# A change to a kernel

A Trainium2 kernel in raw Bass. Each change is traced through the code before it is run; then its result is given, and at the end why.

## The inputs

From the reference program:

~~~python
kernel_name = 'mk_xattn_seq_d1_seqx_r8_5d478d'
_drawn_inputs = setup_inputs
def setup_inputs(seed: int=0):
    np.random.seed(seed)
    _w = jnp.asarray
    def _rec_inputs():
        import jax
        import jax.numpy as jnp
        _rk = jax.random.key(seed)
        x = -0.0002928 + 1 * jax.random.normal(jax.random.fold_in(_rk, 1), (1, 1024, 128), jnp.float32)
        _lenS = 1024 - jax.random.randint(jax.random.fold_in(_rk, 7), (1,), 0, max(1, 1024 // 4) + 1, jnp.int32)
        _lenS2 = 6404 - jax.random.randint(jax.random.fold_in(_rk, 8), (1,), 0, max(1, 6404 // 4) + 1, jnp.int32)
        _ctx_1024P = jax.random.normal(jax.random.fold_in(_rk, 11), (1, 16, 128), jnp.float32)
        _ctx_1024c = jax.random.dirichlet(jax.random.fold_in(_rk, 511), 0.3 * jnp.ones((16,), jnp.float32), (1, 6404))
        _ctx_1024t = jnp.einsum('bsk,bkd->bsd', _ctx_1024c, _ctx_1024P)
        _ctx_1024t = _ctx_1024t * jax.lax.rsqrt(jnp.mean(jnp.square(_ctx_1024t)) + 1e-12) * 0.953939
        ctx_1024 = -1.39393e-06 + 0.999914 * (_ctx_1024t + 0.3 * jax.random.normal(jax.random.fold_in(_rk, 611), (1, 6404, 128), jnp.float32))
        return (x, ctx_1024)
    x, ctx_1024 = _rec_inputs()
    def _L0_xattn_setup():
        import jax, jax.numpy as jnp
        import numpy as np
        N_HEADS, D_MODEL, D_K, D_V = (16, 128, 64, 64)
        B, S = (2, 256)
        key = jax.random.key(seed)
        k = jax.random.split(key, 7)
        s = 1.0 / np.sqrt(D_MODEL)
        return {'input_Q': jax.random.normal(k[0], (B, S, D_MODEL), jnp.float32), 'input_K': jax.random.normal(k[1], (B, S, D_MODEL), jnp.float32), 'input_V': jax.random.normal(k[2], (B, S, D_MODEL), jnp.float32), 'W_Q': jax.random.normal(k[3], (D_MODEL, N_HEADS * D_K), jnp.float32) * s, 'W_K': jax.random.normal(k[4], (D_MODEL, N_HEADS * D_K), jnp.float32) * s, 'W_V': jax.random.normal(k[5], (D_MODEL, N_HEADS * D_V), jnp.float32) * s, 'W_O': jax.random.normal(k[6], (N_HEADS * D_V, D_MODEL), jnp.float32) * s}
    _L0_xattn_all = _L0_xattn_setup()
    _L0_xattn_in = {k: v for k, v in _L0_xattn_all.items() if k in ('W_Q', 'W_K', 'W_V', 'W_O')}
    del _L0_xattn_all
    return {'x': x, 'ctx_1024': ctx_1024, 'L0_xattn_W_Q': _L0_xattn_in['W_Q'], 'L0_xattn_W_K': _L0_xattn_in['W_K'], 'L0_xattn_W_V': _L0_xattn_in['W_V'], 'L0_xattn_W_O': _L0_xattn_in['W_O']}
def setup_inputs(seed=0):
    import zlib
    import numpy as np
    out = dict(_drawn_inputs(seed))
    spreads = {}
    factors = {}
    for name, (base, spread) in spreads.items():
        noise = np.random.default_rng([zlib.crc32(name.encode()), seed]).standard_normal(out[name].shape)
        drawn = base * np.exp(spread * noise) if base else spread * noise
        out[name] = jnp.asarray(drawn.astype(out[name].dtype))
    for name, factor in factors.items():
        out[name] = (out[name] * factor).astype(out[name].dtype)
    return out
~~~

## The kernel

This version passes the check below. Parts that the changes do not touch are left out, as marked.

~~~python
import concourse.bass as bass
from concourse import mybir
from contextlib import ExitStack
F32 = mybir.dt.float32
F32R = mybir.dt.float32r
I32 = mybir.dt.int32
ALU = mybir.AluOpType
ACT = mybir.ActivationFunctionType
AX = mybir.AxisListType
def cross_attention_kernel(nc: bass.Bass, xT: bass.AP, x: bass.AP, ctxT: bass.AP, w_q: bass.AP,
                           w_k: bass.AP, w_v: bass.AP, w_o: bass.AP, out: bass.AP):
    D, NQ = xT.shape
    NK = ctxT.shape[1]
    HD = w_q.shape[1]
    DH = 64
    PAIRS = HD // (2 * DH)
    SCALE = float(DH) ** -0.5
    P = 128
    QH = 512
    NQH = NQ // QH
    QT = NQ // P
    CHUNKS = -(-NK // P)
    LAST_KEYS = NK - (CHUNKS - 1) * P
    BLOCK = 4
    BK = BLOCK * P
    FULL_BLOCKS = NK // BK
    TAIL_KEYS = NK - FULL_BLOCKS * BK
    TAIL_COLS = (CHUNKS - FULL_BLOCKS * BLOCK) * P
    RING = 3
    TAIL_SLOT = RING
    RING_COLS = RING * BK + TAIL_COLS
    LOOP_STEPS = RING * BLOCK
    LOOPS = FULL_BLOCKS // RING - 1
    FIRST_STRAIGHT = 1 + LOOPS * LOOP_STEPS
    assert CHUNKS % RING == 0 and FULL_BLOCKS % RING == 0 and PAIRS % 2 == 0
    EPS = 1e-5
    SUM_MOST, SUM_LEAST = 1e20, 1e-20
    Q_STEPS = [FIRST_STRAIGHT, FIRST_STRAIGHT + 1, FIRST_STRAIGHT + 2, FIRST_STRAIGHT + 4]
    K_NEXT_STEP = BLOCK * FULL_BLOCKS
    INV_PIECES = 4
    INV_STEPS = [FIRST_STRAIGHT + 5, FIRST_STRAIGHT + 6, FIRST_STRAIGHT + 8, FIRST_STRAIGHT + 9]
    LIMIT_STEPS = [FIRST_STRAIGHT + 10, FIRST_STRAIGHT + 12]
    def slot_of(b):
        return TAIL_SLOT if b == FULL_BLOCKS else b % RING
    def straight_uses(last):
        uses = []
        for c in range(CHUNKS):
            if c % BLOCK == 0 and c // BLOCK < FULL_BLOCKS:
                uses.append((c, ("k", c // BLOCK + 1)))
            if not last and c in Q_STEPS:
                uses.append((c, ("q", Q_STEPS.index(c))))
            if not last and c == K_NEXT_STEP:
                uses.append((c, ("k", 0)))
        return uses
    PRO_USES = 5
    PAIR_USES = len(straight_uses(False))
    NEXT_STEP_USE = {last: {c: (n, w) for n, (c, w) in enumerate(straight_uses(last))} for last in (False, True)}
    ctx = ExitStack()
    with ctx:
        def sb(name, shape, dt=F32):
            return ctx.enter_context(nc.sbuf_tensor(name, shape, dt))
        def pb(name, shape):
            return ctx.enter_context(nc.psum_tensor(name, shape, F32))
        def sem(name):
            return ctx.enter_context(nc.semaphore(name))
# ... lines 66 to 70 left out
        wv_sb = sb("wv_sb", [P, 2, 2 * DH])
        ctx_ring = sb("ctx_ring", [P, RING_COLS])
        k_parts = sb("k_parts", [P, 2, RING_COLS], F32R)
        q_parts = sb("q_parts", [P, 2, 2, 2, NQ], F32R)
        probs = sb("probs", [P, max(RING * 2 * NQ, CHUNKS * P)])
        v_ring = sb("v_ring", [P, RING, 2 * DH])
        sums = sb("sums", [P, 2, 2, NQ])
        o_raw = sb("o_raw", [P, NQ])
        inv_sum = sb("inv_sum", [P, NQ])
# ... lines 80 to 104 left out
        p_view = probs[:, 0:RING * 2 * NQ].rearrange("p (s h q) -> p s h q", s=RING, h=2)
        s_ps = pb("s_ps", [P, 2, NQ])
        o_ps = pb("o_ps", [P, NQ])
        kq_ps = pb("kq_ps", [P, QH])
        v_ps = pb("v_ps", [P, QH])
# ... lines 110 to 112 left out
        w_loaded = [sem(f"w_loaded{i}") for i in range(2)]
        ctx_loaded = [sem(f"ctx_loaded{i}") for i in range(RING + 1)]
        consts_ready = sem("consts_ready")
        kq_proj_done = sem("kq_proj_done")
        kq_high_ready = sem("kq_high_ready")
        kq_split = sem("kq_split")
        v_proj_done = sem("v_proj_done")
        v_ready = sem("v_ready")
        scores_ready = sem("scores_ready")
        probs_ready = sem("probs_ready")
        sums_done = sem("sums_done")
        pv_done = sem("pv_done")
        o_raw_ready = sem("o_raw_ready")
# ... lines 126 to 157 left out
        PV_CREDIT, SUM_CREDIT = RING, 2 * RING
        def use(pair, n):
            return PRO_USES + PAIR_USES * pair + n + 1
        def k_use(b, last):
            return [n for n, (_, w) in enumerate(straight_uses(last)) if w == ("k", b)][0]
        def run_pairs(eng, body):
            body(0, 0, True, False)
            with eng.Fori(0, PAIRS // 2 - 1) as i:
                for parity in (1, 0):
                    body(2 * i + (1 if parity else 2), parity, False, False)
            body(PAIRS - 1, 1, False, True)
        def run_steps(eng, step):
            step(0, 0, False)
            with eng.Fori(0, LOOPS) as j:
                for k in range(1, 1 + LOOP_STEPS):
                    step(LOOP_STEPS * j + k, k, True)
            for c in range(FIRST_STRAIGHT, CHUNKS):
                step(c, c, False)
        def cols_of(k, looped):
            b = k // BLOCK
            s = b % RING if looped else slot_of(b)
            return s * BK + (k % BLOCK) * P
        G_CHUNKS_TAIL = CHUNKS - FULL_BLOCKS * BLOCK
        G_BLOCKS = FULL_BLOCKS + 1
        G_TAKES = G_BLOCKS + CHUNKS
        def g_loops(eng, per_pair, per_tile, per_head):
            with eng.Fori(0, PAIRS) as pair:
                per_pair(pair)
                with eng.Fori(0, QT) as t:
                    per_tile(pair, t)
                    for head in range(2):
                        per_head(pair, t, head, 2 * QT * pair + 2 * t + head)
        def g_blocks(eng, body):
            with eng.Fori(0, FULL_BLOCKS) as b:
                body(b, 0)
            body(FULL_BLOCKS, TAIL_SLOT)
        def g_nothing(*_):
            pass
        def if_general(eng, program):
            eng.wait_ge(choice_ready, 1)
            chosen = eng.value_load(use_general[0:1, 0:1], min_val=0, max_val=1)
            with eng.If(chosen > 0):
                program()
        block = ctx.enter_context(nc.Block())
        @block.sync
        def _(sp):
            def load_w(pair, parity):
                cols = bass.ds(pair * 2 * DH, 2 * DH)
                src_q = w_q[:, cols].rearrange("p (h n) -> p h n", h=2)
                for copy in range(2):
                    sp.dma_start(wq_dup[:, parity, :, copy, :], src_q).then_inc(w_loaded[parity], 16)
                sp.dma_start(wk_sb[:, parity, :], w_k[:, cols]).then_inc(w_loaded[parity], 16)
                sp.dma_start(wv_sb[:, parity, :], w_v[:, cols]).then_inc(w_loaded[parity], 16)
            def load_ctx(b, s):
                n = TAIL_KEYS if s == TAIL_SLOT else BK
                sp.dma_start(ctx_ring[:, s * BK:s * BK + n],
                             ctxT[:, bass.ds(b * BK, n)]).then_inc(ctx_loaded[s], 16)
            load_w(0, 0)
            sp.dma_start(xT_sb[:, :], xT).then_inc(x_loaded, 16)
            for b in range(RING):
                load_ctx(b, b)
            load_w(1, 1)
            load_ctx(FULL_BLOCKS, TAIL_SLOT)
            sp.dma_start(x_sb[:, :, :], x.rearrange("(t p) d -> p t d", p=P)).then_inc(xres_loaded, 16)
            sp.dma_start(wo_sb[:, :, :], w_o.rearrange("(t p) d -> p t d", p=P)).then_inc(xres_loaded, 16)
            def rest_of_pair(pair, loop_eng):
                with loop_eng.Fori(1, FULL_BLOCKS // RING) as j:
                    for s in range(RING):
                        sp.wait_ge(v_proj_done, CHUNKS * pair + BLOCK * RING * j + (BLOCK * (s - RING) + BLOCK))
                        load_ctx(RING * j + s, s)
            rest_of_pair(0, sp)
            with sp.Fori(0, PAIRS // 2 - 1) as i:
                for parity in (1, 0):
                    pair = 2 * i + (1 if parity else 2)
                    for b in range(RING):
                        sp.wait_ge(v_proj_done, CHUNKS * pair - CHUNKS + BLOCK * (b + FULL_BLOCKS - RING + 1))
                        load_ctx(b, b)
                    sp.wait_ge(v_proj_done, CHUNKS * pair)
                    load_w(pair + 1, 1 - parity)
                    load_ctx(FULL_BLOCKS, TAIL_SLOT)
                    rest_of_pair(pair, sp)
            for b in range(RING):
                sp.wait_ge(v_proj_done, CHUNKS * (PAIRS - 2) + BLOCK * (b + FULL_BLOCKS - RING + 1))
                load_ctx(b, b)
            sp.wait_ge(v_proj_done, CHUNKS * (PAIRS - 1))
            load_ctx(FULL_BLOCKS, TAIL_SLOT)
            rest_of_pair(PAIRS - 1, sp)
            def general():
                def load_weights(pair):
                    sp.wait_ge(g_taken, G_TAKES * 2 * QT * pair + 1)
                    for n, w in enumerate((w_q, w_k, w_v)):
                        sp.dma_start(g_w[:, n, :], w[:, bass.ds(pair * 2 * DH, 2 * DH)]).then_inc(g_w_loaded, 16)
                def load_blocks(pair, t, head, n):
                    for taken, step in ((0, 1), (G_BLOCKS, BLOCK)):
                        with sp.Fori(0, FULL_BLOCKS) as b:
                            sp.wait_ge(g_taken, G_TAKES * n + b * step + taken + 1)
                            sp.dma_start(ctx_ring[:, 0:BK], ctxT[:, bass.ds(b * BK, BK)]).then_inc(g_ctx_loaded, 16)
                g_loops(sp, load_weights, g_nothing, load_blocks)
# ... lines 256 to 279 left out
        def _(pe):
            pe.sem_inc(pv_done, PV_CREDIT)
            def project_k(b_slot, parity, uses_before, first_use=False):
                n = TAIL_COLS if b_slot == TAIL_SLOT else BK
                pe.wait_ge(kq_split, uses_before)
                nc.tensor.matmul(kq_ps[:, 0:n], wk_sb[:, parity, :], ctx_ring[:, b_slot * BK:b_slot * BK + n],
                                 start=True, stop=True).then_inc(kq_proj_done, 1)
            def project_q(n, parity, uses_before):
                head, h = n // NQH, n % NQH
                if uses_before is not None:
                    pe.wait_ge(kq_split, uses_before)
                nc.tensor.matmul(kq_ps[:, :], wq_dup[:, parity, head, :, :].rearrange("p c n -> p (c n)"),
                                 xT_sb[:, h * QH:(h + 1) * QH], start=True, stop=True).then_inc(kq_proj_done, 1)
            def project_v(cols, parity, before):
                if before is not None:
                    pe.wait_ge(v_ready, before)
                nc.tensor.matmul(v_ps[:, 0:2 * DH], ctx_ring[:, cols:cols + P], wv_sb[:, parity, :],
                                 start=True, stop=True).then_inc(v_proj_done, 1)
            def scores(cols, parity, exps_before):
                for head in range(2):
                    if exps_before is not None:
                        pe.wait_ge(probs_ready, exps_before + head + 1)
                    for h in range(NQH):
                        q = slice(h * QH, (h + 1) * QH)
                        for part in range(2):
                            last = nc.tensor.matmul(s_ps[:, head, q], k_parts[:, head, cols:cols + P],
                                                    q_parts[:, parity, head, part, q],
                                                    start=(part == 0), stop=(part == 1))
                    last.then_inc(scores_ready, 1)
            def pv(p_slot, start, stop):
                for h in range(NQH):
                    q = slice(h * QH, (h + 1) * QH)
                    for head in range(2):
                        rows = slice(head * DH, (head + 1) * DH)
                        last = nc.tensor.matmul(o_ps[rows, q], v_ring[:, p_slot, rows], p_view[:, p_slot, head, q],
                                                start=start, stop=stop)
                last.then_inc(pv_done, 1)
            pe.wait_ge(w_loaded[0], 64)
            pe.wait_ge(x_loaded, 16)
            for n in range(4):
                project_q(n, 0, n if n else None)
            pe.wait_ge(ctx_loaded[0], 16)
            project_k(0, 0, 4)
            project_v(0, 0, None)
            pe.wait_ge(kq_split, PRO_USES)
            scores(0, 0, None)
            def pair_body(pair, parity, first, last):
                step_uses = NEXT_STEP_USE[last]
                g0 = CHUNKS * pair
                if not first:
                    pe.wait_ge(den_taken, NQH * pair)
                def step(c, k, looped):
                    following = k + 1
                    at_end = not looped and following == CHUNKS
                    g = g0 + c
                    if at_end:
                        if not last:
                            pe.wait_ge(kq_split, use(pair, PAIR_USES - 1))
                            scores(0, 1 - parity, 2 * g)
                    else:
                        if following % BLOCK == 0:
                            if looped:
                                pe.wait_ge(kq_split, use(pair, 0) + (c - k) // BLOCK + (k + 1) // BLOCK - 1)
                            else:
                                pe.wait_ge(kq_split, use(pair, k_use(following // BLOCK, last)))
                        scores(cols_of(following, looped), parity, 2 * g)
                    if looped and k % BLOCK == 0:
                        s = (k // BLOCK + 1) % RING
                        loops_before = (c - k) // LOOP_STEPS
                        pe.wait_ge(ctx_loaded[s], (loops_before + (k // BLOCK + 1) // RING + 1
                                                   + pair * (FULL_BLOCKS // RING)) * 16)
                        project_k(s, parity, use(pair, 0) + (c - k) // BLOCK + k // BLOCK - 1)
                    if not looped and c in step_uses:
                        n, (what, b) = step_uses[c]
                        if what == "q":
                            if b == 0:
                                pe.wait_ge(w_loaded[1 - parity], w_need(pair, parity, first))
                            project_q(b, 1 - parity, use(pair, n) - 1)
                        elif b == 0:
                            pe.wait_ge(ctx_loaded[0], (pair + 1) * (16 * (FULL_BLOCKS // RING)) + 16)
                            project_k(0, 1 - parity, use(pair, n) - 1)
                        else:
                            s = slot_of(b)
                            if s == TAIL_SLOT:
                                if first:
                                    pe.wait_ge(consts_ready, 2)
                                pe.wait_ge(ctx_loaded[s], pair * 16 + 16)
                            else:
                                pe.wait_ge(ctx_loaded[s], pair * (16 * (FULL_BLOCKS // RING)) + 16 * (b // RING + 1))
                            project_k(s, parity, use(pair, n) - 1)
                    if at_end:
                        if not last:
                            project_v(0, 1 - parity, g + 1)
                    else:
                        project_v(cols_of(following, looped), parity, g + 1)
                    if not looped and k == 0 and not first:
                        pe.wait_ge(o_raw_ready, NQH * pair)
                    pe.wait_ge(v_ready, g + 1)
                    if at_end and last:
                        pe.wait_ge(probs_ready, 2 * g + 2)
                    pv(k % RING, not looped and k == 0, at_end)
                run_steps(pe, step)
                pe.wait_ge(sums_done, 2 * (g0 + CHUNKS) + SUM_CREDIT)
                if first:
                    pe.wait_ge(consts_ready, 2)
                for h in range(NQH):
                    if h == 0:
                        pe.wait_ge(kq_split, use(pair, len(straight_uses(last)) - 1))
                    else:
                        pe.wait_ge(v_ready, g0 + CHUNKS + (0 if last else 1))
                    for head in range(2):
                        rows = slice(head * DH, (head + 1) * DH)
                        last_mm = nc.tensor.matmul(den_ps[h][rows, :], ones[:, :],
                                                   sums[:, parity, head, h * QH:(h + 1) * QH], start=True, stop=True)
                    last_mm.then_inc(den_done, 1)
            def w_need(pair, parity, first):
                return 64 if first else 32 * pair + (32 + 64 if parity else 64)
            run_pairs(pe, pair_body)
            pe.wait_ge(exact_ready, 1)
            nc.tensor.matmul(s_ps[0:1, 0, 0:1], exact[:, :], ones[:, 0:1], start=True, stop=True).then_inc(exact_counted, 1)
            def general():
                pe.wait_ge(identity_ready, 2)
                def queries(pair, t):
                    pe.wait_ge(g_w_loaded, 48 * pair + 48)
                    pe.wait_ge(g_taken, G_TAKES * 2 * QT * pair + G_TAKES * 2 * t + 1)
                    nc.tensor.matmul(kq_ps[:, 0:P], g_w[:, 0, :], xT_sb[:, bass.ds(t * P, P)],
                                     start=True, stop=True).then_inc(g_q_done, 1)
# ... lines 407 to 448 left out
        def _(act):
            def high_k(slot):
                n = TAIL_COLS if slot == TAIL_SLOT else BK
                cols = slice(slot * BK, slot * BK + n)
                nc.scalar.activation(k_parts[0:DH, 0, cols], kq_ps[0:DH, 0:n], ACT.Copy)
                nc.scalar.activation(k_parts[DH:P, 1, cols], kq_ps[DH:P, 0:n], ACT.Copy).then_inc(kq_high_ready, 1)
            def high_q(n, parity):
                head, h = n // NQH, n % NQH
                nc.scalar.activation(q_parts[:, parity, head, 0, h * QH:(h + 1) * QH], kq_ps[:, :],
                                     ACT.Copy).then_inc(kq_high_ready, 1)
            def exps(g, p_slot):
                act.wait_ge(pv_done, g + (PV_CREDIT - RING + 1))
                act.wait_ge(sums_done, 2 * g + (SUM_CREDIT - 2 * RING + 2))
                for head in range(2):
                    act.wait_ge(scores_ready, 2 * g + head + 1)
                    nc.scalar.activation(p_view[:, p_slot, head, :], s_ps[:, head, :], ACT.Exp,
                                         scale=SCALE).then_inc(probs_ready, 1)
            for n in range(4):
                act.wait_ge(kq_proj_done, n + 1)
                high_q(n, 0)
            act.wait_ge(kq_proj_done, PRO_USES)
            high_k(0)
            exps(0, 0)
            def pair_body(pair, parity, first, last):
                g0 = CHUNKS * pair
                step_uses = NEXT_STEP_USE[last]
                def step(c, k, looped):
                    at_end = not looped and k + 1 == CHUNKS
                    if not (at_end and last):
                        exps(g0 + c + 1, (k + 1) % RING)
                    if looped and k % BLOCK == 0:
                        act.wait_ge(kq_proj_done, use(pair, 0) + (c - k) // BLOCK + k // BLOCK)
                        high_k((k // BLOCK + 1) % RING)
                    if not looped and c in step_uses:
                        n, (what, b) = step_uses[c]
                        act.wait_ge(kq_proj_done, use(pair, n))
                        if what == "q":
                            high_q(b, 1 - parity)
                        else:
                            high_k(slot_of(b))
                run_steps(act, step)
                act.wait_ge(pv_done, g0 + CHUNKS + PV_CREDIT)
                for h in range(NQH):
                    if not first:
                        act.wait_ge(norm_done, NQH * (pair - 1) + h + 1)
                    nc.scalar.activation(o_raw[:, h * QH:(h + 1) * QH], o_ps[:, h * QH:(h + 1) * QH],
                                         ACT.Copy).then_inc(o_raw_ready, 1)
            run_pairs(act, pair_body)
            def general():
                def head_of_tile(pair, t, head, n):
                    def copy_k(b, slot):
                        cols = TAIL_COLS if slot == TAIL_SLOT else BK
                        act.wait_ge(g_k_done, G_BLOCKS * n + b + 1)
                        nc.scalar.activation(g_k[:, 0:cols], kq_ps[:, 0:cols], ACT.Copy).then_inc(g_k_ready, 1)
                    g_blocks(act, copy_k)
                    act.wait_ge(g_row_step, 5 * n + 2)
                    nc.scalar.activation(g_row[:, 0:NK], g_row[:, 0:NK], ACT.Exp, bias=g_bias[:, 0:1], scale=SCALE,
                                         accum_out=g_sum[:, 0:1]).then_inc(g_exp_done, 1)
                    def copy_vp(b, slot):
                        for m in range(G_CHUNKS_TAIL if slot == TAIL_SLOT else BLOCK):
                            act.wait_ge(g_vp_done, CHUNKS * n + BLOCK * b + m + 1)
                            nc.scalar.activation(g_v[:, :], v_ps[:, 0:2 * DH], ACT.Copy)
                            nc.scalar.activation(g_pT[:, :], kq_ps[:, 0:P], ACT.Copy).then_inc(g_vp_ready, 1)
                    g_blocks(act, copy_vp)
                g_loops(act, g_nothing, g_nothing, head_of_tile)
# ... lines 514 to 517 left out
        def _(dve):
            dve.sem_inc(sums_done, SUM_CREDIT)
            def low_k(slot):
                n = TAIL_COLS if slot == TAIL_SLOT else BK
                cols = slice(slot * BK, slot * BK + n)
                nc.vector.tensor_tensor(out=k_parts[DH:P, 0, cols], in0=kq_ps[0:DH, 0:n],
                                        in1=k_parts[0:DH, 0, cols].bitcast(F32), op=ALU.subtract)
                nc.vector.tensor_tensor(out=k_parts[0:DH, 1, cols], in0=kq_ps[DH:P, 0:n],
                                        in1=k_parts[DH:P, 1, cols].bitcast(F32), op=ALU.subtract).then_inc(kq_split, 1)
            def low_q(n, parity):
                head, h = n // NQH, n % NQH
                q = slice(h * QH, (h + 1) * QH)
                nc.vector.tensor_tensor(out=q_parts[:, parity, head, 1, q], in0=kq_ps[:, :],
                                        in1=q_parts[:, parity, head, 0, q].bitcast(F32),
                                        op=ALU.subtract).then_inc(kq_split, 1)
            def take_v(g, slot):
                dve.wait_ge(v_proj_done, g + 1)
                dve.wait_ge(pv_done, g + (PV_CREDIT - RING + 1))
                nc.vector.tensor_copy(v_ring[:, slot, :], v_ps[:, 0:2 * DH]).then_inc(v_ready, 1)
            def add_sums(g, p_slot, parity, new, rows):
                for head in range(2):
                    dve.wait_ge(probs_ready, 2 * g + head + 1)
                    if new:
                        nc.vector.tensor_copy(sums[:, parity, head, :], p_view[:, p_slot, head, :]).then_inc(sums_done, 1)
                    else:
                        dve.wait_ge(sums_done, 2 * g + head + (SUM_CREDIT - 1))
                        nc.vector.tensor_tensor(out=sums[0:rows, parity, head, :], in0=sums[0:rows, parity, head, :],
                                                in1=p_view[0:rows, p_slot, head, :], op=ALU.add).then_inc(sums_done, 1)
            def invert_sums(pair, n):
                w = NQ // INV_PIECES
                dve.wait_ge(den_taken, NQH * pair + n * NQH // INV_PIECES + 1)
                nc.vector.reciprocal(inv_sum[:, n * w:(n + 1) * w], inv_sum[:, n * w:(n + 1) * w]).then_inc(inv_ready, 1)
            def find_limit(pair, n):
                dve.wait_ge(inv_ready, INV_PIECES * pair + INV_PIECES)
                nc.vector.tensor_reduce(out=limits[:, n, bass.ds(pair, 1)], in_=inv_sum[:, :], axis=AX.X,
                                        op=(ALU.max, ALU.min)[n]).then_inc(limits_done, 1)
            for n in range(4):
                dve.wait_ge(kq_high_ready, n + 1)
                low_q(n, 0)
            dve.wait_ge(kq_high_ready, PRO_USES)
            low_k(0)
            take_v(0, 0)
            add_sums(0, 0, 0, True, P)
            def pair_body(pair, parity, first, last):
                g0 = CHUNKS * pair
                step_uses = NEXT_STEP_USE[last]
                def step(c, k, looped):
                    at_end = not looped and k + 1 == CHUNKS
                    g = g0 + c + 1
                    if not (at_end and last):
                        take_v(g, (k + 1) % RING)
                        if at_end:
                            add_sums(g, 0, 1 - parity, True, P)
                        else:
                            add_sums(g, (k + 1) % RING, parity, False,
                                     LAST_KEYS if not looped and k + 2 == CHUNKS else P)
                    if looped and k % BLOCK == 0:
                        dve.wait_ge(kq_high_ready, use(pair, 0) + (c - k) // BLOCK + k // BLOCK)
                        low_k((k // BLOCK + 1) % RING)
                    if not looped and c in step_uses:
                        n, (what, b) = step_uses[c]
                        dve.wait_ge(kq_high_ready, use(pair, n))
                        if what == "q":
                            low_q(b, 1 - parity)
                        else:
                            low_k(slot_of(b))
                    if not first and not looped and c in INV_STEPS:
                        invert_sums(pair - 1, INV_STEPS.index(c))
                    if not first and not looped and c in LIMIT_STEPS:
                        find_limit(pair - 1, LIMIT_STEPS.index(c))
                run_steps(dve, step)
                for h in range(NQH):
                    dve.wait_ge(den_done, NQH * pair + h + 1)
                    if not first:
                        dve.wait_ge(norm_done, NQH * (pair - 1) + h + 1)
                        dve.wait_ge(limits_done, 2 * pair)
                    nc.vector.tensor_copy(inv_sum[:, h * QH:(h + 1) * QH], den_ps[h][:, :]).then_inc(den_taken, 1)
                if last:
                    for n in range(INV_PIECES):
                        invert_sums(pair, n)
                    for n in range(2):
                        find_limit(pair, n)
# ... lines 600 to 618 left out
                def queries(pair, t):
                    dve.wait_ge(g_q_done, QT * pair + t + 1)
                    nc.vector.tensor_copy(g_q[:, :], kq_ps[:, 0:P]).then_inc(g_q_ready, 1)
                def head_of_tile(pair, t, head, n):
                    rows = slice(head * DH, (head + 1) * DH)
                    def take_scores(b, slot):
                        cols = TAIL_KEYS if slot == TAIL_SLOT else BK
                        dve.wait_ge(g_s_done, G_BLOCKS * n + b + 1)
                        nc.vector.tensor_copy(g_row[:, bass.ds(b * BK, cols)], s_ps[:, 0, 0:cols]).then_inc(g_taken, 1)
# ... lines 628 to 677 left out
def kernel(**inputs):
# ... lines 679 to 694 left out
    args = [nc.dram_tensor(n, a.shape, mb.dt.from_np(a.dtype), kind="ExternalInput").ap() for n, a in arrays.items()]
    out = nc.dram_tensor("out_0", x.shape, mb.dt.from_np(x.dtype), kind="ExternalOutput").ap()
# ... lines 697 to 700 left out
~~~

## The check

Each version is built for the chip and then run in the instruction-level simulator with its race detector on. The run must end, and the outputs must be finite and agree with the reference within bounds. A version can fail by a data race, a semaphore race, a deadlock, NaN or inf, wrong values, a read of memory that it has not written, or a refusal by the build. The simulator fills memory that was never written with NaN and refuses most reads of bytes that still belong to an earlier tile. The race detector takes semaphore waits and drains, with what follows from them, as order. Queue order serves between TensorE's matmuls and transposes, except in the row-tile case below; on another engine it does not order a compute instruction's write after an earlier compute instruction's read, whatever the distance. It also counts as data races, when nothing orders them, two engines on one PSUM bank and 32-partition quadrant, reads included; two matmuls from different row tiles of one tiling mode into one bank and quadrant; and two Pool instructions in which different Q7 cores both read or both write the same 16 partitions, the cores being counted from each operand's start partition. A wait on an engine's compute instruction covers its earlier compute instructions. Most reads of SBUF or PSUM bytes last written under another tensor's name are refused, padding included.

## Change 1, to the kernel above

~~~diff
--- before.py
+++ after.py
@@ -29,32 +29,33 @@
     RING = 3
     TAIL_SLOT = RING
     RING_COLS = RING * BK + TAIL_COLS
-    LOOP_STEPS = RING * BLOCK
+    LOOP_CHUNKS = RING * BLOCK
     LOOPS = FULL_BLOCKS // RING - 1
-    FIRST_STRAIGHT = 1 + LOOPS * LOOP_STEPS
+    FIRST_STRAIGHT = 1 + LOOPS * LOOP_CHUNKS
+    V_GROUPS = (CHUNKS + 1) // 2
     assert CHUNKS % RING == 0 and FULL_BLOCKS % RING == 0 and PAIRS % 2 == 0
+    assert CHUNKS % 2 == 1 and V_GROUPS % 2 == 0 and LOOP_CHUNKS % 4 == 0
     EPS = 1e-5
     SUM_MOST, SUM_LEAST = 1e20, 1e-20
-    Q_STEPS = [FIRST_STRAIGHT, FIRST_STRAIGHT + 1, FIRST_STRAIGHT + 2, FIRST_STRAIGHT + 4]
-    K_NEXT_STEP = BLOCK * FULL_BLOCKS
+    def straight_uses(last):
+        c = FIRST_STRAIGHT
+        uses = {(0, "mid"): ("k", 1), (c + 2, "mid"): ("k", FULL_BLOCKS - 1), (c + 6, "mid"): ("k", FULL_BLOCKS)}
+        if not last:
+            uses.update({(c, "mid"): ("q", 0), (c, "end"): ("q", 1), (c + 4, "mid"): ("q", 2),
+                         (c + 8, "mid"): ("q", 3), (c + 10, "mid"): ("k", 0)})
+        return uses
     INV_PIECES = 4
-    INV_STEPS = [FIRST_STRAIGHT + 5, FIRST_STRAIGHT + 6, FIRST_STRAIGHT + 8, FIRST_STRAIGHT + 9]
-    LIMIT_STEPS = [FIRST_STRAIGHT + 10, FIRST_STRAIGHT + 12]
+    INV_STEPS = [FIRST_STRAIGHT + 2 + 2 * n for n in range(INV_PIECES)]
+    LIMIT_STEPS = [INV_STEPS[-1] + 2, INV_STEPS[-1] + 4]
     def slot_of(b):
         return TAIL_SLOT if b == FULL_BLOCKS else b % RING
-    def straight_uses(last):
-        uses = []
-        for c in range(CHUNKS):
-            if c % BLOCK == 0 and c // BLOCK < FULL_BLOCKS:
-                uses.append((c, ("k", c // BLOCK + 1)))
-            if not last and c in Q_STEPS:
-                uses.append((c, ("q", Q_STEPS.index(c))))
-            if not last and c == K_NEXT_STEP:
-                uses.append((c, ("k", 0)))
-        return uses
+    LOOP_USES = LOOPS * RING
+    def numbered(last):
+        ordered = sorted(straight_uses(last), key=lambda at: (at[0], at[1] == "end"))
+        return {at: (n + (LOOP_USES if n else 0), *straight_uses(last)[at]) for n, at in enumerate(ordered)}
+    STRAIGHT_USES = {last: numbered(last) for last in (False, True)}
     PRO_USES = 5
-    PAIR_USES = len(straight_uses(False))
-    NEXT_STEP_USE = {last: {c: (n, w) for n, (c, w) in enumerate(straight_uses(last))} for last in (False, True)}
+    PAIR_USES = len(straight_uses(False)) + LOOP_USES
     ctx = ExitStack()
     with ctx:
         def sb(name, shape, dt=F32):
@@ -73,7 +74,7 @@
         k_parts = sb("k_parts", [P, 2, RING_COLS], F32R)
         q_parts = sb("q_parts", [P, 2, 2, 2, NQ], F32R)
         probs = sb("probs", [P, max(RING * 2 * NQ, CHUNKS * P)])
-        v_ring = sb("v_ring", [P, RING, 2 * DH])
+        v_ring = sb("v_ring", [P, 2, 2, 2 * DH])
         sums = sb("sums", [P, 2, 2, NQ])
         o_raw = sb("o_raw", [P, NQ])
         inv_sum = sb("inv_sum", [P, NQ])
@@ -159,7 +160,13 @@
         def use(pair, n):
             return PRO_USES + PAIR_USES * pair + n + 1
         def k_use(b, last):
-            return [n for n, (_, w) in enumerate(straight_uses(last)) if w == ("k", b)][0]
+            if 1 < b <= LOOP_USES + 1:
+                return b - 1
+            return [n for n, what, m in STRAIGHT_USES[last].values() if (what, m) == ("k", b)][0]
+        def groups(pair, n):
+            return V_GROUPS * pair + n + 2
+        def v_place(k):
+            return (1, 1) if k in (0, CHUNKS) else (k // 2 % 2, k % 2)
         def run_pairs(eng, body):
             body(0, 0, True, False)
             with eng.Fori(0, PAIRS // 2 - 1) as i:
@@ -169,10 +176,20 @@
         def run_steps(eng, step):
             step(0, 0, False)
             with eng.Fori(0, LOOPS) as j:
-                for k in range(1, 1 + LOOP_STEPS):
-                    step(LOOP_STEPS * j + k, k, True)
-            for c in range(FIRST_STRAIGHT, CHUNKS):
+                for k in range(1, 1 + LOOP_CHUNKS, 2):
+                    step(LOOP_CHUNKS * j + k, k, True)
+            for c in range(FIRST_STRAIGHT, CHUNKS, 2):
                 step(c, c, False)
+        def chunks_of(c, k):
+            return [(c + 1, k + 1)] if k == 0 else [(c + 1, k + 1), (c + 2, k + 2)]
+        def use_in(pair, c, k, looped, place, last):
+            if looped:
+                if place == "mid" and (k + 1) % BLOCK == 0:
+                    n = (k + 1) // BLOCK
+                    return use(pair, 0) + (c - k) // BLOCK + n, "k", None, (n + 1) % RING
+            elif (c, place) in STRAIGHT_USES[last]:
+                n, what, b = STRAIGHT_USES[last][c, place]
+                return use(pair, n), what, b, slot_of(b)
         def cols_of(k, looped):
             b = k // BLOCK
             s = b % RING if looped else slot_of(b)
@@ -223,23 +240,23 @@
             def rest_of_pair(pair, loop_eng):
                 with loop_eng.Fori(1, FULL_BLOCKS // RING) as j:
                     for s in range(RING):
-                        sp.wait_ge(v_proj_done, CHUNKS * pair + BLOCK * RING * j + (BLOCK * (s - RING) + BLOCK))
+                        sp.wait_ge(v_proj_done, groups(pair, LOOP_CHUNKS // 2 * j + (BLOCK // 2 * (s - RING + 1) - 1)))
                         load_ctx(RING * j + s, s)
             rest_of_pair(0, sp)
             with sp.Fori(0, PAIRS // 2 - 1) as i:
                 for parity in (1, 0):
                     pair = 2 * i + (1 if parity else 2)
                     for b in range(RING):
-                        sp.wait_ge(v_proj_done, CHUNKS * pair - CHUNKS + BLOCK * (b + FULL_BLOCKS - RING + 1))
+                        sp.wait_ge(v_proj_done, groups(pair - 1, BLOCK // 2 * (b + FULL_BLOCKS - RING + 1) - 1))
                         load_ctx(b, b)
-                    sp.wait_ge(v_proj_done, CHUNKS * pair)
+                    sp.wait_ge(v_proj_done, groups(pair - 1, V_GROUPS - 1))
                     load_w(pair + 1, 1 - parity)
                     load_ctx(FULL_BLOCKS, TAIL_SLOT)
                     rest_of_pair(pair, sp)
             for b in range(RING):
-                sp.wait_ge(v_proj_done, CHUNKS * (PAIRS - 2) + BLOCK * (b + FULL_BLOCKS - RING + 1))
+                sp.wait_ge(v_proj_done, groups(PAIRS - 2, BLOCK // 2 * (b + FULL_BLOCKS - RING + 1) - 1))
                 load_ctx(b, b)
-            sp.wait_ge(v_proj_done, CHUNKS * (PAIRS - 1))
+            sp.wait_ge(v_proj_done, groups(PAIRS - 2, V_GROUPS - 1))
             load_ctx(FULL_BLOCKS, TAIL_SLOT)
             rest_of_pair(PAIRS - 1, sp)
             def general():
@@ -290,11 +307,9 @@
                     pe.wait_ge(kq_split, uses_before)
                 nc.tensor.matmul(kq_ps[:, :], wq_dup[:, parity, head, :, :].rearrange("p c n -> p (c n)"),
                                  xT_sb[:, h * QH:(h + 1) * QH], start=True, stop=True).then_inc(kq_proj_done, 1)
-            def project_v(cols, parity, before):
-                if before is not None:
-                    pe.wait_ge(v_ready, before)
-                nc.tensor.matmul(v_ps[:, 0:2 * DH], ctx_ring[:, cols:cols + P], wv_sb[:, parity, :],
-                                 start=True, stop=True).then_inc(v_proj_done, 1)
+            def project_v(pos, cols, parity):
+                return nc.tensor.matmul(v_ps[:, pos * P:(pos + 1) * P], ctx_ring[:, cols:cols + P],
+                                        wv_sb[:, parity, :], start=True, stop=True)
             def scores(cols, parity, exps_before):
                 for head in range(2):
                     if exps_before is not None:
@@ -306,12 +321,12 @@
                                                     q_parts[:, parity, head, part, q],
                                                     start=(part == 0), stop=(part == 1))
                     last.then_inc(scores_ready, 1)
-            def pv(p_slot, start, stop):
+            def pv(p_slot, v_at, start, stop):
                 for h in range(NQH):
                     q = slice(h * QH, (h + 1) * QH)
                     for head in range(2):
                         rows = slice(head * DH, (head + 1) * DH)
-                        last = nc.tensor.matmul(o_ps[rows, q], v_ring[:, p_slot, rows], p_view[:, p_slot, head, q],
+                        last = nc.tensor.matmul(o_ps[rows, q], v_ring[:, v_at[0], v_at[1], rows], p_view[:, p_slot, head, q],
                                                 start=start, stop=stop)
                 last.then_inc(pv_done, 1)
             pe.wait_ge(w_loaded[0], 64)
@@ -320,73 +335,81 @@
                 project_q(n, 0, n if n else None)
             pe.wait_ge(ctx_loaded[0], 16)
             project_k(0, 0, 4)
-            project_v(0, 0, None)
+            project_v(v_place(0)[1], 0, 0).then_inc(v_proj_done, 1)
             pe.wait_ge(kq_split, PRO_USES)
             scores(0, 0, None)
             def pair_body(pair, parity, first, last):
-                step_uses = NEXT_STEP_USE[last]
                 g0 = CHUNKS * pair
                 if not first:
                     pe.wait_ge(den_taken, NQH * pair)
-                def step(c, k, looped):
-                    following = k + 1
-                    at_end = not looped and following == CHUNKS
-                    g = g0 + c
-                    if at_end:
+                def chunk_scores(c, k, looped):
+                    if k == CHUNKS and not looped:
                         if not last:
                             pe.wait_ge(kq_split, use(pair, PAIR_USES - 1))
-                            scores(0, 1 - parity, 2 * g)
+                            scores(0, 1 - parity, 2 * (g0 + c - 1))
+                        return
+                    if k % BLOCK == 0:
+                        if looped:
+                            pe.wait_ge(kq_split, use(pair, 0) + (c - k) // BLOCK + k // BLOCK - 1)
+                        else:
+                            pe.wait_ge(kq_split, use(pair, k_use(k // BLOCK, last)))
+                    scores(cols_of(k, looped), parity, 2 * (g0 + c - 1))
+                def projection(c, k, looped, place):
+                    found = use_in(pair, c, k, looped, place, last)
+                    if found is None:
+                        return
+                    count, what, b, s = found
+                    if what == "q":
+                        if b == 0:
+                            pe.wait_ge(w_loaded[1 - parity], w_need(pair, parity, first))
+                        project_q(b, 1 - parity, count - 1)
+                        return
+                    turns = FULL_BLOCKS // RING
+                    if looped:
+                        pe.wait_ge(ctx_loaded[s], (turns * pair + (c - k) // LOOP_CHUNKS
+                                                   + ((k + 1) // BLOCK + 1) // RING + 1) * 16)
+                    elif s == TAIL_SLOT:
+                        pe.wait_ge(ctx_loaded[s], pair * 16 + 16)
+                        if first:
+                            pe.wait_ge(consts_ready, 2)
                     else:
-                        if following % BLOCK == 0:
-                            if looped:
-                                pe.wait_ge(kq_split, use(pair, 0) + (c - k) // BLOCK + (k + 1) // BLOCK - 1)
-                            else:
-                                pe.wait_ge(kq_split, use(pair, k_use(following // BLOCK, last)))
-                        scores(cols_of(following, looped), parity, 2 * g)
-                    if looped and k % BLOCK == 0:
-                        s = (k // BLOCK + 1) % RING
-                        loops_before = (c - k) // LOOP_STEPS
-                        pe.wait_ge(ctx_loaded[s], (loops_before + (k // BLOCK + 1) // RING + 1
-                                                   + pair * (FULL_BLOCKS // RING)) * 16)
-                        project_k(s, parity, use(pair, 0) + (c - k) // BLOCK + k // BLOCK - 1)
-                    if not looped and c in step_uses:
-                        n, (what, b) = step_uses[c]
-                        if what == "q":
-                            if b == 0:
-                                pe.wait_ge(w_loaded[1 - parity], w_need(pair, parity, first))
-                            project_q(b, 1 - parity, use(pair, n) - 1)
-                        elif b == 0:
-                            pe.wait_ge(ctx_loaded[0], (pair + 1) * (16 * (FULL_BLOCKS // RING)) + 16)
-                            project_k(0, 1 - parity, use(pair, n) - 1)
+                        pe.wait_ge(ctx_loaded[s], pair * (16 * turns) + 16 * (b // RING + 1 if b else turns + 1))
+                    project_k(s, 1 - parity if b == 0 else parity, count - 1)
+                def step(c, k, looped):
+                    todo = chunks_of(c, k)
+                    chunk_scores(*todo[0], looped)
+                    projection(c, k, looped, "mid")
+                    pe.wait_ge(v_ready, groups(pair, -1) + (c + 1) // 2)
+                    for following, n in todo:
+                        if n == CHUNKS and not looped:
+                            if not last:
+                                group = project_v(v_place(0)[1], 0, 1 - parity)
                         else:
-                            s = slot_of(b)
-                            if s == TAIL_SLOT:
-                                if first:
-                                    pe.wait_ge(consts_ready, 2)
-                                pe.wait_ge(ctx_loaded[s], pair * 16 + 16)
-                            else:
-                                pe.wait_ge(ctx_loaded[s], pair * (16 * (FULL_BLOCKS // RING)) + 16 * (b // RING + 1))
-                            project_k(s, parity, use(pair, n) - 1)
-                    if at_end:
-                        if not last:
-                            project_v(0, 1 - parity, g + 1)
+                            group = project_v(v_place(n)[1], cols_of(n, looped), parity)
+                    group.then_inc(v_proj_done, 1)
+                    if len(todo) > 1:
+                        chunk_scores(*todo[1], looped)
+                    if k == 0 and not looped and not first:
+                        pe.wait_ge(o_raw_ready, NQH * pair)
+                    if k == 0:
+                        pv(0, v_place(0), True, False)
                     else:
-                        project_v(cols_of(following, looped), parity, g + 1)
-                    if not looped and k == 0 and not first:
-                        pe.wait_ge(o_raw_ready, NQH * pair)
-                    pe.wait_ge(v_ready, g + 1)
-                    if at_end and last:
-                        pe.wait_ge(probs_ready, 2 * g + 2)
-                    pv(k % RING, not looped and k == 0, at_end)
+                        pv(k % RING, v_place(k), False, False)
+                        pe.wait_ge(v_ready, groups(pair, 0) + (c + 1) // 2)
+                        ends = not looped and k + 2 == CHUNKS
+                        if ends and last:
+                            pe.wait_ge(probs_ready, 2 * (g0 + CHUNKS))
+                        pv((k + 1) % RING, v_place(k + 1), False, ends)
+                    projection(c, k, looped, "end")
                 run_steps(pe, step)
                 pe.wait_ge(sums_done, 2 * (g0 + CHUNKS) + SUM_CREDIT)
                 if first:
                     pe.wait_ge(consts_ready, 2)
                 for h in range(NQH):
                     if h == 0:
-                        pe.wait_ge(kq_split, use(pair, len(straight_uses(last)) - 1))
+                        pe.wait_ge(kq_split, use(pair, LOOP_USES + len(straight_uses(last)) - 1))
                     else:
-                        pe.wait_ge(v_ready, g0 + CHUNKS + (0 if last else 1))
+                        pe.wait_ge(v_ready, groups(pair, V_GROUPS - 1))
                     for head in range(2):
                         rows = slice(head * DH, (head + 1) * DH)
                         last_mm = nc.tensor.matmul(den_ps[h][rows, :], ones[:, :],
@@ -471,21 +494,22 @@
             exps(0, 0)
             def pair_body(pair, parity, first, last):
                 g0 = CHUNKS * pair
-                step_uses = NEXT_STEP_USE[last]
-                def step(c, k, looped):
-                    at_end = not looped and k + 1 == CHUNKS
-                    if not (at_end and last):
-                        exps(g0 + c + 1, (k + 1) % RING)
-                    if looped and k % BLOCK == 0:
-                        act.wait_ge(kq_proj_done, use(pair, 0) + (c - k) // BLOCK + k // BLOCK)
-                        high_k((k // BLOCK + 1) % RING)
-                    if not looped and c in step_uses:
-                        n, (what, b) = step_uses[c]
-                        act.wait_ge(kq_proj_done, use(pair, n))
+                def high_halves(c, k, looped, place):
+                    found = use_in(pair, c, k, looped, place, last)
+                    if found is not None:
+                        count, what, b, s = found
+                        act.wait_ge(kq_proj_done, count)
                         if what == "q":
                             high_q(b, 1 - parity)
                         else:
-                            high_k(slot_of(b))
+                            high_k(s)
+                def step(c, k, looped):
+                    for n, (chunk, m) in enumerate(chunks_of(c, k)):
+                        if not (last and not looped and m == CHUNKS):
+                            exps(g0 + chunk, m % RING)
+                        if n == 0:
+                            high_halves(c, k, looped, "mid")
+                    high_halves(c, k, looped, "end")
                 run_steps(act, step)
                 act.wait_ge(pv_done, g0 + CHUNKS + PV_CREDIT)
                 for h in range(NQH):
@@ -530,10 +554,12 @@
                 nc.vector.tensor_tensor(out=q_parts[:, parity, head, 1, q], in0=kq_ps[:, :],
                                         in1=q_parts[:, parity, head, 0, q].bitcast(F32),
                                         op=ALU.subtract).then_inc(kq_split, 1)
-            def take_v(g, slot):
-                dve.wait_ge(v_proj_done, g + 1)
-                dve.wait_ge(pv_done, g + (PV_CREDIT - RING + 1))
-                nc.vector.tensor_copy(v_ring[:, slot, :], v_ps[:, 0:2 * DH]).then_inc(v_ready, 1)
+            def take_v(count, place, n, pv_before):
+                dve.wait_ge(v_proj_done, count)
+                dve.wait_ge(pv_done, pv_before + PV_CREDIT)
+                group, pos = place
+                nc.vector.tensor_copy(v_ring[:, group, pos:pos + n, :].rearrange("p n d -> p (n d)"),
+                                      v_ps[:, pos * P:(pos + n) * P]).then_inc(v_ready, 1)
             def add_sums(g, p_slot, parity, new, rows):
                 for head in range(2):
                     dve.wait_ge(probs_ready, 2 * g + head + 1)
@@ -556,31 +582,36 @@
                 low_q(n, 0)
             dve.wait_ge(kq_high_ready, PRO_USES)
             low_k(0)
-            take_v(0, 0)
+            take_v(1, v_place(0), 1, 0)
             add_sums(0, 0, 0, True, P)
             def pair_body(pair, parity, first, last):
                 g0 = CHUNKS * pair
-                step_uses = NEXT_STEP_USE[last]
-                def step(c, k, looped):
-                    at_end = not looped and k + 1 == CHUNKS
-                    g = g0 + c + 1
-                    if not (at_end and last):
-                        take_v(g, (k + 1) % RING)
-                        if at_end:
-                            add_sums(g, 0, 1 - parity, True, P)
-                        else:
-                            add_sums(g, (k + 1) % RING, parity, False,
-                                     LAST_KEYS if not looped and k + 2 == CHUNKS else P)
-                    if looped and k % BLOCK == 0:
-                        dve.wait_ge(kq_high_ready, use(pair, 0) + (c - k) // BLOCK + k // BLOCK)
-                        low_k((k // BLOCK + 1) % RING)
-                    if not looped and c in step_uses:
-                        n, (what, b) = step_uses[c]
-                        dve.wait_ge(kq_high_ready, use(pair, n))
+                def low_halves(c, k, looped, place):
+                    found = use_in(pair, c, k, looped, place, last)
+                    if found is not None:
+                        count, what, b, s = found
+                        dve.wait_ge(kq_high_ready, count)
                         if what == "q":
                             low_q(b, 1 - parity)
                         else:
-                            low_k(slot_of(b))
+                            low_k(s)
+                def step(c, k, looped):
+                    todo = chunks_of(c, k)
+                    if k == 0:
+                        take_v(groups(pair, 0), v_place(1), 1, g0)
+                    else:
+                        alone = last and not looped and k + 2 == CHUNKS
+                        take_v(groups(pair, 0) + (c + 1) // 2, v_place(k + 1), 1 if alone else 2, g0 + c)
+                    for n, (chunk, m) in enumerate(todo):
+                        if not looped and m == CHUNKS:
+                            if not last:
+                                add_sums(g0 + chunk, 0, 1 - parity, True, P)
+                        else:
+                            add_sums(g0 + chunk, m % RING, parity, False,
+                                     LAST_KEYS if not looped and m + 1 == CHUNKS else P)
+                        if n == 0:
+                            low_halves(c, k, looped, "mid")
+                    low_halves(c, k, looped, "end")
                     if not first and not looped and c in INV_STEPS:
                         invert_sums(pair - 1, INV_STEPS.index(c))
                     if not first and not looped and c in LIMIT_STEPS:
~~~

### Trace

1. Hunks in order.
 - Constants: `LOOP_CHUNKS`, `V_GROUPS`, a dictionary `straight_uses`, new inverse and limit steps, numbered uses.
 - `v_ring` becomes [P,2,2,128].
 - Helpers `k_use`, `groups`, `v_place`, `chunks_of`, `use_in`; steps now cover two chunks.
 - SP: `v_proj_done` thresholds.
 - PE: V goes to two 128-column parts of `v_ps`, and `pv` takes a V place. Step order and the final den waits change.
 - ACT: exps and high halves in the new order.
 - DVE: `take_v` copies one or two chunks; low halves are reordered.

2. Numbers. NK=6404 gives CHUNKS=51, LAST_KEYS=4, FULL_BLOCKS=12 and LOOPS=3. FIRST_STRAIGHT=37 and V_GROUPS=26. The new asserts hold: 51 is odd, 26 is even, 12%4=0. Steps are c=0, then 1,3..35 looped, then 37..49. Step c handles scores for c+1 and c+2, and pv for c and c+1. Step 0 does scores 1 and pv 0; step 49 does pv 49 and 50. All 51 pvs occur once, so `pv_done` still counts chunks.

3. Do the K/Q use numbers agree on three engines? Non-last order: (0,mid)=0, loops 1..9, (37,mid)=10, (37,end)=11, 39→12, 41→13, 43→14, 45→15, 47→16. `PAIR_USES`=8+9=17. Looped `use_in` at k=3,7,11 gives `3j+n` with n=1,2,3, hence 1..9. The last pair has 0, 1..9, 10 (c=39) and 11 (c=43). Each `project_*` waits `count - 1`, and ACT and DVE wait `count`. The numbers are consistent.

4. Is each K block ready before its scores? Block 1 is projected at step 0 and first scored at step 3. Looped blocks 2,3,4 are projected at c=3,7,11 into slots 2,0,1 and scored from 7,11,15. The looped wait for k=4, j=1 is `use(pair,0)+3+1-1`, which is loop use 3, block 4. `k_use` gives 40→9, 44→12 and 48→14. Chunk 51 waits `use(pair, 16)`, the next pair's block 0. Slot overwrites: block 3 over block 0 at c=7, block 11 over 8 at c=39, block 0 over 9 at c=47. The old scores precede the projection on PE, and `act.wait_ge(kq_proj_done, count)` covers them. Closed.

5. ctx loads. Looped threshold: block 2 gives 1, block 3 gives (3//3)+1=2, block 4 gives 2, plus j and 4 per pair. Straight block 11 needs 4 loads; next block 0 needs `turns + 1`=5. The tail needs one per pair. All match the SP increments.

6. Can SP overwrite a ctx slot early? V group n covers chunks 2n and 2n+1; group 0 covers chunk 1. The replaced block b-3 ends in group 2(b-3)+1=6j+2s-5, and the code gives `6*j + 2*(s-2) - 1`, the same. For the next pair, block b replaces b+9: group 2b+19, again equal. Tail and weights wait for group 25, which includes chunk 50. The K projection of a block precedes its last V. No cycle arises: block b is loaded after step 4b-11 and needed at 4b-5, while group 25 needs only block 0, released by group 19.

7. Counts of `v_proj_done` and `v_ready`. The prologue gives 1, step 0 gives 2, step c gives 26·pair+2+(c+1)/2, and step 49 gives 26·pair+27. That equals `groups(pair+1,-1)`. PE waits `groups(pair, -1) + (c + 1) // 2` before writing `v_ps`, so the preceding group has been copied. One increment follows the second matmul; PE completes matmuls in order, so both halves have landed. Both use `start=True` without accumulation; the Trainium skill's PSUM page says this clears bits, not data, so the first half survives.

8. Does the DVE copy the right columns? Step 0: chunk 1 at position 1 goes to (0,1). Step 1: chunks 2,3 go to (1,0),(1,1), and (1,1) held chunk 0. `take_v` waits for pv count g0+1, so chunk 0 is consumed. Middle, c=15: chunks 16,17 go to group 0, previously 12,13; the wait covers pv through 14. Looped k=12,13 give (0,0),(0,1), and chunks 24,25 share that k and also belong in group 0, since 12 is a multiple of four. Step 49: chunk 50 at (1,0) and the next chunk 0 at (1,1), matching `v_place(0)`. In the last pair, `alone` copies only chunk 50, so no unwritten columns are needed. Next step 0 overwrites (0,1), which held chunk 49, after all pvs of the previous pair. This overwrite is ordered too.

9. Is pv fed and ordered? The first `chunk_scores` waits for both exps of c, the second for those of c+1. The final last-pair wait is `2 * (g0 + CHUNKS)`. V for c is covered by the early `v_ready` wait, V for c+1 by `groups(pair, 0) + (c + 1) // 2`. Prob slots use chunk%3, and 12 and 51 are multiples of three.

10. Possible deadlock at step c? exps(c+1) needs pv c-2 and exps(c+2) needs pv c-1, both issued in the previous step. Their sums requirements are c-2 and c-1, also finished in the previous DVE step. DVE begins with `take_v`, whose PE projection follows only scores c+1 and the mid projection. The mid projection needs an earlier split, already before this `take_v`. For (37,end), PE reaches it after pv 38; ACT follows exps 39 and DVE follows sum 39. The next use at 39 waits for that split, which DVE performs before step 39's `take_v`. No circular wait appears.

11. Bank conflicts. `s_ps` writes wait per head for the exp, and each head owns two banks. `kq_ps` moves PE→ACT→DVE→PE through three semaphores, and `v_ps` moves PE→DVE→PE. At pair end the den waits are use 16 (11 for the last pair) and V group 25. The `den_ps` definition is left out, but if it shares those banks these waits and `den_taken` at the next pair order it.

12. Sums and inverses. Chunk 50 keeps `LAST_KEYS`, since `m + 1 == CHUNKS`. Chunk 51 starts the other parity. Inverses run at 39,41,43,45 and limits at 47,49, all actual steps. `find_limit` waits for four pieces, and the new den copy waits `limits_done`, 2·pair.

13. Legality and names. `v_ring` slices flatten contiguously, at most 256 fp32 columns from one PSUM bank. Growth is 512 bytes per partition. Symbolic `(c + 1) // 2` is the same kind of expression as the existing symbolic floor divisions, with an even dividend. Whether the left-out aliases or general-path views name `v_ring` is unseen.

14. Weighing: no fault was found. The riskiest access is the step-1 overwrite of `v_ring[:,1,1,:]`, holding chunk 0's V, closed by `dve.wait_ge(pv_done, pv_before + PV_CREDIT)` with `g0 + c`. The forecast is that the version passes, with residual doubt in the unseen lines.

Verdict before the run: it passes the check (chance of passing: 88 in 100).

### Result

The version passed the check.

## Why change 1 passed

A near version failed with a data race:

~~~text
PsumBankConflict: PSUM bank conflict (core 0): PE WRITE(v_ps) and the earlier DVE READ(v_ps) both use PSUM bank 7, partitions 0-31, and nothing orders them: the earlier instruction is DVE instruction #7 and engine PE is only synchronized with DVE instructions through #6.
Prior Instruction I-5788 : DVE TensorCopy wait:S[pv_done]>=3 out=[dt.float32@v_ring_set+384:[[512, 128], [1, 128]]] in=[dt.float32@v_ps_set+128:[[512, 128], [1, 128]]]  update:S[v_ready]++1
[cut]
~~~

From that version to this one:

~~~diff
--- before.py
+++ after.py
@@ -380,4 +380,5 @@
                     chunk_scores(*todo[0], looped)
                     projection(c, k, looped, "mid")
+                    pe.wait_ge(v_ready, groups(pair, -1) + (c + 1) // 2)
                     for following, n in todo:
                         if n == CHUNKS and not looped:
@@ -392,5 +393,4 @@
                         pe.wait_ge(o_raw_ready, NQH * pair)
                     if k == 0:
-                        pe.wait_ge(v_ready, groups(pair, -1))
                         pv(0, v_place(0), True, False)
                     else:
~~~

The easiest place to break is the reuse of `v_ps`, now written without `project_v`'s own wait. Here `pe.wait_ge(v_ready, groups(pair, -1) + (c + 1) // 2)` stands before the projections. It asks for 1 at step 0 of pair 0 and 2 at step 1, so every earlier copy out of `v_ps` is finished.

The near version lacks that line. It has only `pe.wait_ge(v_ready, groups(pair, -1))` ahead of the first `pv`, after the projection. Its message names the earlier read: DVE instruction #7, I-5788, from `v_ps_set+128` to `v_ring_set+384`, which is `take_v(1, v_place(0), 1, 0)`. PE was synchronized through #6 only, the end of `low_k(0)`, by `kq_split`. The writing matmul is not printed; it is likely chunk 1's projection in step 0, also at position 1.

From step 3 on the previous step's `groups(pair, 0) + (c + 1) // 2` already gives the needed count. At step 1 the near version has waited only for 1 where 2 is needed, so that projection and `pv` of chunk 1 look open too (not run).

The rule on two engines and one PSUM bank and quadrant stands in the message; the Trainium skill's PSUM page has the same hazard.

On a chip. No chip run of this version is shown, and a pass in the simulator leaves that open.

The trace in hindsight. The forecast was right, and step 7 decided it: it closed the `v_ps` reuse with the line that the near version lacks. Step 14 ranked the `v_ring` overwrite first instead.

Step 10, "follows only scores c+1 and the mid projection": it also follows the `v_ready` wait, which needs the previous `take_v`; there is still no cycle. Its "also finished in the previous DVE step" holds for the sums of c-1 only: those of c-2 are added one DVE step earlier still, which is just as safe.

Step 6, "group 25 needs only block 0": it also reads chunk 50 from the tail slot, loaded earlier.

Step 4, "44→12 and 48→14": so for all pairs but the last, where `k_use` gives 10 and 11.

Steps 11 and 13 left `den_ps` and aliases of `v_ring` open, as those lines are left out; the pass settles both for the checker.

To carry over. When a wait moves out of a helper that overwrites PSUM and a step takes two chunks, count the semaphore before the first overwrites, at the prologue and steps 0 and 1. A wait placed before the later consumer can cover the steady loop and still miss these.
